# A change to a kernel

A Trainium2 kernel in raw Bass. Each change is traced through the code before it is run; then its result is given, and at the end why.

## The inputs

The reference program's inputs, by name, type and shape:

~~~text
x: float32 [4, 512, 128]
ctx_1024: float32 [4, 77, 128]
mask_1xSxS2_ff0: float32 [1, 512, 77]
L0_attn_wq: float32 [128, 128]
L0_attn_bq: float32 [128]
L0_attn_wk: float32 [128, 128]
L0_attn_bk: float32 [128]
L0_attn_wv: float32 [128, 128]
L0_attn_bv: float32 [128]
L0_attn_wo: float32 [128, 128]
L0_attn_bo: float32 [128]
L0_xattn_Wq: float32 [128, 128]
L0_xattn_bq: float32 [128]
L0_xattn_Wk: float32 [128, 128]
L0_xattn_bk: float32 [128]
L0_xattn_Wv: float32 [128, 128]
L0_xattn_bv: float32 [128]
L0_xattn_Wo: float32 [128, 128]
L0_xattn_bo: float32 [128]
L0_ffn_gate_w: float32 [128, 8]
L0_ffn_gate_b: float32 [8]
L0_ffn_w1: float32 [8, 128, 1024]
L0_ffn_b1: float32 [8, 1024]
L0_ffn_w2: float32 [8, 512, 128]
L0_ffn_b2: float32 [8, 128]
L1_attn_wq: float32 [128, 128]
L1_attn_bq: float32 [128]
L1_attn_wk: float32 [128, 128]
L1_attn_bk: float32 [128]
L1_attn_wv: float32 [128, 128]
L1_attn_bv: float32 [128]
L1_attn_wo: float32 [128, 128]
L1_attn_bo: float32 [128]
L1_xattn_kernel_q: float32 [128, 128]
L1_xattn_bias_q: float32 [128]
L1_xattn_kernel_k: float32 [128, 128]
L1_xattn_bias_k: float32 [128]
L1_xattn_kernel_v: float32 [128, 128]
L1_xattn_bias_v: float32 [128]
L1_ffn_w1: float32 [512, 128]
L1_ffn_conv_w: float32 [512, 1, 3]
L1_ffn_conv_b: float32 [512]
L1_ffn_w2: float32 [128, 512]
~~~

## The kernel

This version passes the check below. Parts that the changes do not touch are left out, as marked.

~~~python
from contextlib import ExitStack
import math
import numpy as np
import concourse.bass as bass
from concourse import mybir
from concourse.alu_op_type import AluOpType as ALU
ACT = mybir.ActivationFunctionType
AX = mybir.AxisListType
F32 = mybir.dt.float32
BF16 = mybir.dt.bfloat16
I32 = mybir.dt.int32
U32 = mybir.dt.uint32
P = 128
NB, S, D = 4, 512, 128
QT = S // P
NT = NB * QT
NH, HD = 16, 8
SC = 77
HG = 4
UNITS = NH // HG
# ... lines 21 to 26 left out
NE, FF = 8, 512
# ... lines 28 to 32 left out
VW = 32
# ... lines 34 to 36 left out
Q_RUNS = ((0, 3, 0, True), (3, 2, 1, True), (5, 1, 2, True))
K_RUNS = ((0, 3, 0, False), (3, 2, 0, False), (5, 1, 0, False))
def wait(e, sem, value):
    if isinstance(value, int) and value <= 0:
# ... lines 41 to 46 stand in the diff
        self.kt = -(-keys // P)
        self.kp = min(keys, P)
        self.first = UN * order
        def item(q, n_q, h, n_h, n):
            return range(q, q + n_q), range(h, h + 2 * n_h - 1, 2), n
        if keys < P:
            self.items = [item(q, 2, j, 2, keys) for j in (1, 0) for q in range(0, QT, 2)]
        elif causal:
            self.items = [item(0, 1, 1, 2, P), item(1, 1, 1, 2, 2 * P), item(0, 1, 0, 2, P),
# ... lines 56 to 62 left out
A0, X0, A1 = Attention("A0", 0, 0, S, True), Attention("X0", 1, 1, SC, False), Attention("A1", 3, 2, S, False)
ATTS = (A0, X0, A1)
STREAMS = (range(0, 2 * UN), range(2 * UN, 3 * UN))
def layer(g):
    return ATTS[g // UN]
def batch(g):
    return g % UN // UNITS
def last_of_stream(g):
    return (2 if g < 2 * UN else 3) * UN - 1
def chunk_at(g):
    return sum(layer(u).kt for u in range(g))
def maxima_beside(g, c):
# ... lines 75 to 77 left out
    items, kt = layer(g + 2).items, layer(g).kt
# ... lines 79 to 111 left out
def qf_read_by(a, b, z):
    if a is X0 or b == 0:
        return split_number(a, b, 0 if a is A1 else z)
    return split_number(a, b - 1, z) + 1
def stacked_by(a, b, z):
    if z == 0:
        return 16 * RUNS * (NB * a.order + b + 1)
    return 16 * RUNS * (b + 1 if a is A0 else NB + 1 if a is X0 else NB + 2 + b)
def build(nc, d, out):
    es = ExitStack()
    with es:
        def sb(name, shape, dt=F32):
            return es.enter_context(nc.sbuf_tensor(name, shape, dt))
        def ps(name, shape, dt=F32):
# ... lines 126 to 133 stand in the diff
        xs = sb("x_sb", [P, NT, D])
        stats = sb("stats", [P, QT, 6])
        mv = sb("mv", [P, QT, 2])
        var = sb("var", [P, QT])
        rstd = sb("rstd", [P, QT])
        mhalf = sb("mhalf", [P, QT])
        xn = sb("xn", [P, QT, D])
        xnT = sb("xnT", [P, 2, S])
        ident = sb("ident", [P, P])
        identb = sb("identb", [P, P], BF16)
        ones_row = sb("ones_row", [1, P])
        pair_q, even_q = sb("pair_q", [P, 2 * P], BF16), sb("even_q", [P, 2 * P], BF16)
        behind_pair, behind_even = sb("behind_pair", [P, 2 * P], BF16), sb("behind_even", [P, 2 * P], BF16)
        parts = sb("parts", [P, 2, 3, S], BF16)
        rest = sb("rest", [P, 2, S])
        vraw = sb("vraw", [P, NT, D])
        vx = sb("vx", [P, NB, D])
        stk = sb("stk", [P, UNITS, 2, 2, S], BF16)
        fill = sb("fill", [P, 2, S], BF16)
        vsl = sb("vsl", [P, UNITS, QT, HG, VW])
        mx = sb("mx", [P, 2, 2, 2, QT])
        neg = sb("neg", [P, 2, 2, 2, 2, QT], BF16)
        negT = sb("negT", [8 * QT, 2, P], BF16)
        probs = sb("probs", [P, 2, HG, S])
        oT = sb("oT", [P, 2, S])
        rec = sb("rec", [P, QT, HG])
        otok = sb("otok", [P, 2, QT, D])
        okT = sb("okT", [P, S])
        wts = {}
        for a in ATTS:
            wts[a.name] = {k: sb(f"{a.name}_{k}", [P, D]) for k in ("wq", "wk", "wv", "wo")}
            wts[a.name] |= {k: sb(f"{a.name}_{k}", [P, 1]) for k in ("bq", "bk", "bv")}
            wts[a.name] |= {"bo": sb(f"{a.name}_bo", [P, D])}
        wsw = [sb(f"A0_w{k}_swapped", [P, D]) for k in "qk"]
        bsw = [sb(f"A0_b{k}_swapped", [P, 1]) for k in "qk"]
        cos_sin = sb("cos_sin", [P, 2, S])
        qf = cos_sin
        ctxT = sb("ctxT", [P, NB * SC])
# ... lines 172 to 179 left out
        before = sb("before", [P, P], BF16)
# ... lines 181 to 203 left out
        xw = {k: sb(f"X1_{k}", [P, D]) for k in ("wq", "wk", "wv")}
        xb_ = {k: sb(f"X1_{k}", [P, 1]) for k in ("bq", "bk")}
# ... lines 206 to 217 left out
        onesf = sb("onesf", [P, P])
        f_amax, f_scale, f_back = sb("f_amax", [P, QT]), sb("f_scale", [P, QT]), sb("f_back", [P, QT])
        f_xT = stk[:].rearrange("p u z h n -> p (u z h n)").bitcast(F32)[:, 0:NB * (S + 2)].rearrange("p (b n) -> p b n", b=NB)
        f_cur = sb("f_cur", [P, 2, P + 2])
# ... lines 222 to 231 stand in the diff
        scr_kx = nc.dram_tensor("stack_kx", [NH, HD, GR, NB, SC], BF16).ap()
        s_x0, s_x = sem("s_x0"), sem("s_x")
        s_w, s_later, s_experts = sem("s_w"), sem("s_later"), sem("s_experts")
        s_padded, s_padb = sem("s_padded"), sem("s_padb")
        s_fill, s_filled0, s_filled = sem("s_fill"), sem("s_filled0"), sem("s_filled")
        s_const = sem("s_const")
        s_stat, s_aggr, s_var, s_rstd = sem("s_stat"), sem("s_aggr"), sem("s_var"), sem("s_rstd")
        s_xn = sem("s_xn")
        s_out = sem("s_out")
# ... lines 241 to 247 stand in the diff
        def x_tile(t, n=1):
            return xs[:, bass.ds(t, n), :]
        def tile_of(t):
            return xs[:, t, :]
        def take_wait(e):
            e.memset(dve_step[:], 0.0)
        def moments_dve(e, ln, b):
# ... lines 255 to 257 left out
            else:
                e.wait_ge(*x_at[(ln - 1, b)])
            wait(e, s_xn, n)
# ... lines 261 to 268 left out
            e.tensor_scalar(var[:], mv[:, :, 1], EPS, None, ALU.add).then_inc(s_var, 1)
        def normalise(e, ln, b):
            n = 4 * ln + b
            e.wait_ge(s_rstd, n + 1)
            if n:
                e.wait_ge(*turned_at[n - 1])
# ... lines 275 to 278 left out
        def normed_dve(e, ln, b, kept=False):
# ... lines 280 to 282 left out
        def paced_dve(e, ln, first, second, kept=False):
            def normed(b):
# ... lines 285 to 288 left out
            for b in range(0, NB - 2):
                first(b)
                normed(b + 1)
                moments_dve(e, ln, b + 2)
                second(b)
            first(NB - 2)
            normed(NB - 1)
            second(NB - 2)
            first(NB - 1)
            second(NB - 1)
# ... lines 299 to 328 stand in the diff
            for b in range(0, NB - 2):
                first(b)
                norm(b + 1)
                second(b)
            first(NB - 2)
            norm(NB - 1)
            second(NB - 2)
            first(NB - 1)
# ... lines 337 to 339 left out
        def heads(h):
            return h % 2, h // 2
        def rows_of(j):
# ... lines 343 to 358 stand in the diff
                    j, pp = heads(h)
                    r = rows_of(j)
                    o = bank[:, at:at + keys]
                    at += keys
                    mm = e.matmul(o, stk[r, slot, 0, pp, qt * P:(qt + 1) * P], stk[r, slot, 1, pp, 0:keys],
                                  start=True, stop=not a.causal)
                    if a.causal:
# ... lines 366 to 388 stand in the diff
            e.wait_ge(s["neg_hi"], g + 1)
# ... lines 390 to 406 stand in the diff
            a, slot, b = layer(g), g % UNITS, batch(g)
            e.wait_ge(s["stacked_q"], stacked_by(a, b, 0))
            e.wait_ge(s["stacked_k"], stacked_by(a, b, 1))
            if g >= UNITS:
                e.wait_ge(s["scores"], 2 * chunk0[g - UNITS + 1])
            hh = slice(slot * HG, (slot + 1) * HG)
            e.dma_start(stk[:, slot, 0], scr[a.name][0, b, hh].rearrange("(i j) d t n -> (j d t) i n", j=2))\
                .then_inc(s["slot"][slot], 16)
            if a is X0:
                e.dma_start(stk[:, slot, 1, :, 0:SC], scr_kx[hh, :, :, b, :].rearrange("(i j) d t n -> (j d t) i n", j=2))\
                    .then_inc(s["slot"][slot], 16)
            else:
                e.dma_start(stk[:, slot, 1], scr[a.name][1, b, hh].rearrange("(i j) d t n -> (j d t) i n", j=2))\
                    .then_inc(s["slot"][slot], 16)
        def values_pool(e, g):
            a, slot, b = layer(g), g % UNITS, batch(g)
# ... lines 423 to 429 stand in the diff
                value_wait(e, a, b)
                i = e.tensor_copy(vsl[:, slot, :, :, 0:HD],
                                  vraw[:, QT * b:QT * (b + 1), slot * HG * HD:(slot + 1) * HG * HD]
                                  .rearrange("p t (h d) -> p t h d", h=HG))
            i.then_inc(s["values"], 1)
        def value_wait(e, a, b):
            if a is A0:
                e.wait_ge(s["up_act"], b + 1)
# ... lines 438 to 444 stand in the diff
                e.wait_ge(s["shifted"][slot], 16 * (g // UNITS + 1))
            q0 = a.first_query(kt)
# ... lines 447 to 458 stand in the diff
            return (kt if layer(g).kt > 1 else g) % 2
        def exp_act(e, g, kt, j):
            a = layer(g)
            n = S - a.first_query(kt)
            e.wait_ge(s["scores"], 2 * (chunk0[g] + kt) + j + 1)
            if j == 0:
# ... lines 465 to 535 stand in the diff
            else:
                e.wait_ge(s_later, 16 * len(later))
            e.wait_ge(s_xn, 4 * a.ln + b + 1)
            xb = x_tile(4 * b, QT)
            e.tensor_tensor(xb, xb, wts[a.name]["bo"][:].unsqueeze(1).to_broadcast([P, QT, D]), ALU.add)\
# ... lines 541 to 589 stand in the diff
            if step == 0:
# ... lines 591 to 597 stand in the diff
            elif step == 1:
                e.wait_ge(s["part1"], n + 1)
                e.tensor_tensor(rest[:, z, 0:k], src, parts[:, z, 0, 0:k], ALU.subtract).then_inc(s["rest"], 1)
            elif step == 2:
                e.wait_ge(s["rest"], n + 1)
                e.tensor_copy(parts[:, z, 1, 0:k], rest[:, z, 0:k]).then_inc(s["part2"], 1)
            else:
                e.wait_ge(s["part2"], n + 1)
                e.tensor_tensor(parts[:, z, 2, 0:k], rest[:, z, 0:k], parts[:, z, 1, 0:k], ALU.subtract)\
                    .then_inc(s["part3"], 1)
        def stack_sp(e, a, b, z):
            e.wait_ge(s["part3"], split_number(a, b, z) + 1)
# ... lines 610 to 614 left out
            for first, rows, part, same in (K_RUNS if z else Q_RUNS):
                src = parts[:, z, part:part + (1 if same else rows), 0:n]
                if same and rows > 1:
                    src = src.to_broadcast([P, rows, n])
                e.dma_start(to[:, first:first + rows, :], src).then_inc(s["stacked_k" if z else "stacked_q"], 16)
        def beside_pe(e, g, place, part):
            task, a, b = BESIDE.get((g, place), (None, None, None))
            if task == "turn" and part == 0:
                norm_pe(e, a.ln, b)
            elif task == "q":
                stage_q_pe(e, a, b, 0, part)
            elif task == "k":
                stage_q_pe(e, a, b, 1, part)
            elif task == "v":
                stage_v_pe(e, a, b, part)
            elif task == "merge" and part == 0:
                merge_pe(e, a, b)
            elif task == "proj":
                proj_pe(e, a, b, part)
# ... lines 634 to 645 left out
        def beside_dve(e, g, place):
            task, a, b = BESIDE.get((g, place), (None, None, None))
            if task == "proj":
                proj_dve(e, a, b)
        def beside_pool(e, g, step):
            if g in NORM_IN:
# ... lines 652 to 654 left out
                elif step == 1:
                    normalise(e, a.ln, b)
                elif step == 2:
                    bias_pool(e, a, b)
            if g in SPLIT_IN:
# ... lines 660 to 666 stand in the diff
                for i in range(4):
                    for k in beside[i]:
# ... lines 669 to 749 stand in the diff
                    beside_act(e, g, "b")
                if c == 3:
                    beside_act(e, g, "c")
# ... lines 753 to 758 stand in the diff
                neg_pool(e, g + 2)
            if g < last_of_stream(g):
                values_pool(e, g + 1)
            if a.kt == 1:
                for step in range(4):
                    beside_pool(e, g, step)
# ... lines 765 to 772 stand in the diff
                weights_sp(e, g)
            if g == W_PIECES:
                parts_out_sp(e)
            if g == W_PIECES + 1:
                e.wait_ge(m["zeroed"], 1)
# ... lines 778 to 791 stand in the diff
        def end_dve(e, g):
            if layer(g) is X0:
                finish_dve(e, g - 1)
            finish_dve(e, g)
            proj_dve(e, layer(g), NB - 1)
        up_banks = [bank_st[0][:, 0], bank_st[0][:, 1], bank_st[1][:, 0], bank_st[1][:, 1]]
        def roped(z):
            return probs[:, 1, z]
        def stage0_pe(e, b):
            x, w = turned_x(e, 0, b), wts["A0"]
            for i, t in enumerate((w["wq"], wsw[0], w["wk"], wsw[1])):
                wait(e, s["up_dve"], 4 * (b - 1) + i + 1)
                e.matmul(up_banks[i], t[:], x, start=True, stop=True).then_inc(s["up_in"], 1)
            wait(e, s["up_act"], b)
            for j in range(QT):
                i = e.matmul(bank_pv[:, j * D:(j + 1) * D], x[:, j * P:(j + 1) * P], w["wv"][:], start=True, stop=True)
            i.then_inc(s["up_in"], 1)
            xnT_free[b] = (s["up_in"], 5 * (b + 1))
        def stage0_dve(e, b):
            for z in range(2):
                e.wait_ge(s["up_in"], 5 * b + 2 * z + 1)
                wait(e, s["roped"], 2 * (b - 1) + z + 1)
                e.scalar_tensor_tensor(probs[:, 0, z], up_banks[2 * z], wts["A0"]["bk" if z else "bq"][:], cos_sin[:, 0],
                                       ALU.add, ALU.mult).then_inc(s["up_dve"], 1)
                e.wait_ge(s["up_in"], 5 * b + 2 * z + 2)
                e.scalar_tensor_tensor(probs[:, 0, 2 + z], up_banks[2 * z + 1], bsw[z][:], cos_sin[:, 1],
                                       ALU.add, ALU.mult).then_inc(s["up_dve"], 1)
        def rest0_dve(e, b):
            for z in range(2):
                n = 2 * b + z
                e.wait_ge(s["part1"], n + 1)
                wait(e, s["part3"], n - 1)
                e.tensor_tensor(rest[:, z], roped(z), parts[:, z, 0], ALU.subtract).then_inc(s["rest"], 1)
        def roped_pool(e, b):
            for z in range(2):
                e.wait_ge(s["up_dve"], 4 * b + 2 * z + 2)
                wait(e, s["rest"], 2 * (b - 1) + z + 1)
                e.tensor_tensor(roped(z), probs[:, 0, z], probs[:, 0, 2 + z], ALU.add).then_inc(s["roped"], 1)
        def part3_pool(e, b):
            for z in range(2):
                e.wait_ge(s["part2"], 2 * b + z + 1)
                wait(e, s["stacked_k" if z else "stacked_q"], 16 * RUNS * b)
                e.tensor_tensor(parts[:, z, 2], rest[:, z], parts[:, z, 1], ALU.subtract).then_inc(s["part3"], 1)
        def stage0_act(e, b):
            e.wait_ge(s["up_in"], 5 * (b + 1))
            e.copy(vraw[:, QT * b:QT * (b + 1)].rearrange("p q d -> p (q d)"), bank_pv[:]).then_inc(s["up_act"], 1)
# ... lines 838 to 1066 left out
            e.tensor_scalar(small["tiles"][:], small["count"][:], -0.5 + 0.5 / P, ROUND, ALU.add, ALU.add)\
# ... lines 1068 to 1074 left out
            e.tensor_tensor(small["base"][:], small["cum"][:], small["count"][:], ALU.subtract).then_inc(m["base"], 1)
# ... lines 1076 to 1079 left out
            e.scalar_tensor_tensor(place[:], small["base"][:].unsqueeze(1).to_broadcast([P, NT, NE]),
                                   float(P), bank_max[0][:, 0:NT * NE].rearrange("p (t n) -> p t n", n=NE),
                                   ALU.mult, ALU.add).then_inc(m["place"], 1)
# ... lines 1083 to 1164 left out
        def moe_pe(e, ln):
# ... lines 1166 to 1192 left out
            def turn(k, loaded):
                e.wait_ge(m["tile_in"][k], loaded)
                e.transpose(bank_misc[:, 0:P], x_in[:, k], ident[:]).then_inc(m["xT"], 1)
            def hidden(t, k, ex, z):
# ... lines 1197 to 1201 left out
                mm = e.matmul(o, onesb[:], b1p[:, bass.ds(ex * (2 * FF) + z * FF, FF)], start=False, stop=True)
                if z == 1:
                    mm.then_inc(m["hidden"], 1)
            def turn_act(t):
                e.wait_ge(m["act"], t + 1)
                for c in range(FC):
                    mm = e.transpose(t_bank[:, c * P:(c + 1) * P], act[:, c * P:(c + 1) * P], ident[:])
# ... lines 1209 to 1221 left out
            first = experts(0)[0]
            for z in range(2):
                hidden(0, 0, first, z)
            def step(t, n, ex):
                k = n % 2
                more = not isinstance(t, int)
# ... lines 1228 to 1327 left out
        def cross_dve(e, ln):
# ... lines 1329 to 1331 left out
            def scores(b):
# ... lines 1333 to 1337 left out
                e.tensor_reduce(x_neg[:], x_lg[:], AX.X, ALU.max, negate=True).then_inc(c["neg"], 1)
# ... lines 1339 to 1375 left out
        def ffn_dve(e, ln):
# ... lines 1377 to 1426 left out
            def add(t, b, j):
# ... lines 1428 to 1446 left out
        def ffn_pe(e, ln):
# ... lines 1448 to 1456 left out
            def conv(t, j):
                e.wait_ge(f["cur"], t + 1)
                bank = bank_max[j % 2][:]
# ... lines 1460 to 1593 left out
        def _(e):
# ... lines 1595 to 1611 left out
            e.affine_select(out=ident[:], in_=ident[:], compare_op=ALU.is_equal, fill=0.0, base=0,
                            pattern=[[-1, P]], channel_multiplier=1)
            e.affine_select(out=before[:], in_=onesb[:], compare_op=ALU.is_gt, fill=0.0, base=0,
                            pattern=[[1, P]], channel_multiplier=-1)
# ... lines 1616 to 1621 left out
            for t, op, base in ((pair_q, ALU.is_ge, 0), (even_q, ALU.is_equal, 0), (behind_pair, ALU.is_ge, -2),
                                (behind_even, ALU.is_equal, -1)):
                i = e.affine_select(out=t[:], in_=t[:], compare_op=op, fill=0.0, base=base,
                                    pattern=[[1, 2 * P]], channel_multiplier=-2)
            i.then_inc(s_const, 1)
            e.wait_ge(s_const, 3)
            e.affine_select(out=pair_q[:], in_=pair_q[:], compare_op=ALU.is_ge, fill=0.0, base=1,
                            pattern=[[-1, 2 * P]], channel_multiplier=2).then_inc(s_const, 1)
# ... lines 1630 to 1659 left out
    for name, src in (("A0", "L0_attn_"), ("A1", "L1_attn_")):
# ... lines 1661 to 1692 left out
~~~

## The check

Each version is built for the chip and then run in the instruction-level simulator with its race detector on. The run must end, and the outputs must be finite and agree with the reference within bounds. A version can fail by a data race, a semaphore race, a deadlock, NaN or inf, wrong values, a read of memory that it has not written, or a refusal by the build. The simulator fills memory that was never written with NaN and refuses most reads of bytes that still belong to an earlier tile. The race detector takes semaphore waits and drains, with what follows from them, as order. Queue order serves between TensorE's matmuls and transposes, except in the row-tile case below; on another engine it does not order a compute instruction's write after an earlier compute instruction's read, whatever the distance. It also counts as data races, when nothing orders them, two engines on one PSUM bank and 32-partition quadrant, reads included; two matmuls from different row tiles of one tiling mode into one bank and quadrant; and two Pool instructions in which different Q7 cores both read or both write the same 16 partitions, the cores being counted from each operand's start partition. A wait on an engine's compute instruction covers its earlier compute instructions. Most reads of SBUF or PSUM bytes last written under another tensor's name are refused, padding included.

## Change 1, to the kernel above

~~~diff
--- before.py
+++ after.py
@@ -41,6 +41,7 @@
         return
     e.wait_ge(sem, value)
 SLOT_DMAS = 2
+TURNS = 3
 class Attention:
     def __init__(self, name, ln, order, keys, causal):
         self.name, self.ln, self.order, self.keys, self.causal = name, ln, order, keys, causal
@@ -126,8 +127,10 @@
             return es.enter_context(nc.psum_tensor(name, shape, dt))
         def sem(name):
             return es.enter_context(nc.semaphore(name))
-        s = {n: sem(f"att_{n}") for n in """misc_in misc_out up_in up_dve up_act part1 rest part2 part3 roped
-            stacked_q stacked_k values max_in max_out neg_hi neg scores probs pv pv_out reciprocal biased""".split()}
+        s = {n: sem(f"att_{n}") for n in """up_in up_dve up_act part1 rest part2 part3 roped
+            stacked_q stacked_k values neg_hi neg scores probs masked pv pv_out reciprocal biased""".split()}
+        s["filled"] = [sem(f"filled{i}") for i in range(TURNS)]
+        s["emptied"] = [sem(f"emptied{i}") for i in range(TURNS)]
         s["slot"] = [sem(f"slot{i}") for i in range(UNITS)]
         s["shifted"] = [sem(f"shifted{i}") for i in range(UNITS)]
         chunk0 = [chunk_at(g) for g in range(3 * UN + 1)]
@@ -222,10 +225,10 @@
         f_h, f_hm = probs[:, 0, 0:2], probs[:, 0, 2:4]
         f_hq, f_hT = parts[:, 0, 0:2], parts[:, 1, 0:2]
         f_hmax, f_hscale, f_hback = sb("f_hmax", [P, 2]), sb("f_hscale", [P, 2]), sb("f_hback", [P, 2])
-        bank_max = [ps(f"bank_max{i}", [P, S]) for i in range(2)]
+        bank_turn = [ps(f"bank_turn{i}", [P, S]) for i in range(TURNS)]
+        bank_max, bank_misc = bank_turn[0:2], bank_turn[2]
         bank_st = [ps(f"bank_st{i}", [P, 2, S]) for i in range(2)]
         bank_pv = ps("bank_pv", [P, S])
-        bank_misc = ps("bank_misc", [P, S])
         scr_xn = nc.dram_tensor("routed_tokens", [MT * P, D], F32).ap()
         scr_y = nc.dram_tensor("expert_outputs", [MT * P, D], F32).ap()
         scr = {a.name: nc.dram_tensor(f"stack_{a.name}", [2, NB, NH, HD, GR, S], BF16).ap() for a in ATTS}
@@ -241,7 +244,7 @@
         s_zero, s_pin, s_p, s_b1p, s_xq = sem("s_zero"), sem("s_pin"), sem("s_p"), sem("s_b1p"), sem("s_xq")
         x_done = {n: sem(f"{n}_x") for n in ("M0", "X1", "F1")}
         block = es.enter_context(nc.Block())
-        misc_no, max_no = {}, {}
+        place_no, jobs = {}, [0] * TURNS
         turned_at, xnT_free, x_at = {}, {}, {}
         for b in range(NB):
             x_at |= {(2, b): (x_done["M0"], b + 1), (4, b): (x_done["X1"], b + 1)}
@@ -299,30 +302,50 @@
         def norm_pool(e, ln, b):
             e.wait_ge(s_var, 4 * ln + b + 1)
             e.tensor_tensor(rstd[:], var[:], mhalf[:], ALU.pow).then_inc(s_rstd, 1)
-        def take_misc(e, key):
-            misc_no[key] = len(misc_no)
-            wait(e, s["misc_out"], misc_no[key])
-        def misc_filled(e, key):
-            e.wait_ge(s["misc_in"], misc_no[key] + 1)
-        def misc_emptied(e, key):
-            e.wait_ge(s["misc_out"], misc_no[key] + 1)
+        taken, away = [0], [0] * TURNS
+        last_take = [-TURNS + i for i in range(TURNS)]
+        OPEN = 10 ** 6
+        def take_bank(e, key, i=None, out=0):
+            if i is None:
+                there = [k for k in range(TURNS) if away[k] <= taken[0]] or [k for k in range(TURNS) if away[k] < OPEN]
+                i = min(there, key=lambda k: last_take[k])
+            taken[0] += 1
+            last_take[i], away[i] = taken[0], out if out == OPEN else taken[0] + out
+            place_no[key] = (i, jobs[i])
+            jobs[i] += 1
+            wait(e, s["emptied"][i], place_no[key][1])
+            return bank_turn[i]
+        def close_bank(key, out):
+            away[place_no[key][0]] = taken[0] + out
+        def bank_of(key):
+            return bank_turn[place_no[key][0]]
+        def filled(key):
+            i, n = place_no[key]
+            return s["filled"][i], n + 1
+        def emptied(key):
+            i, n = place_no[key]
+            return s["emptied"][i], n + 1
+        def is_filled(key):
+            return s["filled"][place_no[key][0]]
+        def is_emptied(key):
+            return s["emptied"][place_no[key][0]]
         def norm_pe(e, ln, b):
             n = 4 * ln + b
             e.wait_ge(s_xn, n + 1)
-            take_misc(e, ("turn", n))
+            bank = take_bank(e, ("normed", n), None if ln in (A0.ln, X0.ln, A1.ln) else 2, out=3)
             for j in range(QT):
-                i = e.transpose(bank_misc[:, j * P:(j + 1) * P], xn[:, j, :], ident[:])
-            i.then_inc(s["misc_in"], 1)
-            turned_at[n] = (s["misc_in"], misc_no[("turn", n)] + 1)
+                i = e.transpose(bank[:, j * P:(j + 1) * P], xn[:, j, :], ident[:])
+            i.then_inc(is_filled(("normed", n)), 1)
+            turned_at[n] = filled(("normed", n))
         def norm_act(e, ln, b):
             n = 4 * ln + b
-            misc_filled(e, ("turn", n))
+            e.wait_ge(*filled(("normed", n)))
             if n > 1:
                 e.wait_ge(*xnT_free[n - 2])
-            e.copy(xnT[:, n % 2], bank_misc[:]).then_inc(s["misc_out"], 1)
+            e.copy(xnT[:, n % 2], bank_of(("normed", n))[:]).then_inc(is_emptied(("normed", n)), 1)
         def turned_x(e, ln, b):
             n = 4 * ln + b
-            misc_emptied(e, ("turn", n))
+            e.wait_ge(*emptied(("normed", n)))
             return xnT[:, n % 2]
         def between(e, norm, first, second):
             norm(0)
@@ -343,16 +366,12 @@
             return slice(HR * j, HR * (j + 1))
         def half(t, j):
             return t[rows_of(j), P * j:P * (j + 1)]
-        def take_max(e, key):
-            n = max_no[key] = len(max_no)
-            wait(e, s["max_out"], n - 1)
-            return bank_max[n % 2]
         def max_pe(e, g, m):
             a, slot = layer(g), g % UNITS
             tiles, hs, keys = a.items[m]
             if m == 0:
                 e.wait_ge(s["slot"][slot], 16 * SLOT_DMAS * (g // UNITS + 1))
-            bank = take_max(e, (g, m))
+            bank = take_bank(e, (g, m))
             at = 0
             for qt in tiles:
                 for h in hs:
@@ -366,23 +385,23 @@
                         o = o[:, qt * P:(qt + 1) * P]
                         e.matmul(o, half(pair_q, j), half(behind_pair, j), start=False, stop=False)
                         mm = e.matmul(o, half(even_q, j), half(behind_even, j), start=False, stop=True)
-            mm.then_inc(s["max_in"], 1)
+            mm.then_inc(is_filled((g, m)), 1)
         def max_dve(e, g, m):
             a = layer(g)
             tiles, hs, keys = a.items[m]
             k = len(tiles) * len(hs)
-            n = max_no[(g, m)]
             if m == 0:
                 wait(e, s["neg"], g - 1)
-            e.wait_ge(s["max_in"], n + 1)
+            e.wait_ge(*filled((g, m)))
             o = mx[:, g % 2, hs.start % 2, hs.start // 2:hs.start // 2 + len(hs), tiles.start:tiles.stop]
             e.tensor_reduce(o.rearrange("p h q -> p q h"),
-                            bank_max[n % 2][:, 0:k * keys].rearrange("p (q h k) -> p q h k", q=len(tiles), h=len(hs)),
-                            AX.X, ALU.max, negate=True).then_inc(s["max_out"], 1)
+                            bank_of((g, m))[:, 0:k * keys].rearrange("p (q h k) -> p q h k", q=len(tiles), h=len(hs)),
+                            AX.X, ALU.max, negate=True).then_inc(is_emptied((g, m)), 1)
         def neg_pool(e, g):
-            e.wait_ge(s["max_out"], max_no[(g, len(layer(g).items) - 1)] + 1)
+            for m in range(len(layer(g).items) - TURNS, len(layer(g).items)):
+                e.wait_ge(*emptied((g, m)))
             if g > 1:
-                e.wait_ge(s["max_in"], max_no[("turn", g - 2)] + 1)
+                e.wait_ge(*filled(("turn", g - 2)))
             src = mx[:, g % 2].rearrange("p j h q -> p j (h q)")
             of = neg[:, g % 2].rearrange("p j c h q -> p j c (h q)")
             e.tensor_copy(of[:, :, 0], src).then_inc(s["neg_hi"], 1)
@@ -390,17 +409,17 @@
             e.tensor_tensor(of[:, :, 1], src, of[:, :, 0], ALU.subtract).then_inc(s["neg"], 1)
         def turn_pe(e, g):
             e.wait_ge(s["neg"], g + 1)
-            bank = take_max(e, ("turn", g))
+            bank = take_bank(e, ("turn", g))
             e.transpose(bank[:].bitcast(BF16)[0:8 * QT, 0:P], neg[:, g % 2].rearrange("p j c h q -> p (j c h q)"),
-                        identb[:]).then_inc(s["max_in"], 1)
+                        identb[:]).then_inc(is_filled(("turn", g)), 1)
         def turn_dve(e, g):
-            n = max_no[("turn", g)]
-            e.wait_ge(s["max_in"], n + 1)
+            e.wait_ge(*filled(("turn", g)))
             if g > 1:
                 e.wait_ge(s["shifted"][(g - 2) % UNITS], 16 * ((g - 2) // UNITS + 1))
-            e.tensor_copy(negT[:, g % 2, :], bank_max[n % 2][:].bitcast(BF16)[0:8 * QT, 0:P]).then_inc(s["max_out"], 1)
+            e.tensor_copy(negT[:, g % 2, :], bank_of(("turn", g))[:].bitcast(BF16)[0:8 * QT, 0:P])\
+                .then_inc(is_emptied(("turn", g)), 1)
         def shift_sp(e, g):
-            e.wait_ge(s["max_out"], max_no[("turn", g)] + 1)
+            e.wait_ge(*emptied(("turn", g)))
             e.dma_start(stk[TERMS:P:P // (2 * SHIFT), g % UNITS, 0].rearrange("r h n -> r (h n)"),
                         negT[:, g % 2, :]).then_inc(s["shifted"][g % UNITS], 16)
         def load_sp(e, g):
@@ -423,7 +442,7 @@
             if g >= UNITS:
                 e.wait_ge(s["pv"], chunk0[g - UNITS + 1])
             if a is X0:
-                misc_emptied(e, ("v", X0, 0))
+                e.wait_ge(*emptied(("v", X0.ln, 0)))
                 i = e.tensor_copy(vsl[0:SC, slot, 0, :, 0:HD],
                                   vx[0:SC, b, slot * HG * HD:(slot + 1) * HG * HD].rearrange("p (h d) -> p h d", h=HG))
             else:
@@ -438,7 +457,7 @@
             elif b < 2:
                 e.wait_ge(s["up_act"], NB + 3 * (b + 1))
             else:
-                misc_emptied(e, ("v", A1, b))
+                e.wait_ge(*emptied(("v", A1.ln, b)))
         def scores_pe(e, g, kt, i):
             a, slot, j, pp = layer(g), g % UNITS, i // 2, i % 2
             if kt == 0 and i == 0:
@@ -447,12 +466,8 @@
             if pp == 0:
                 wait(e, s["probs"], 2 * (chunk0[g] + kt - 1) + j + 1)
             r = rows_of(j)
-            o = bank_st[j][0:a.kp, pp, 0:S - q0]
-            mm = e.matmul(o, stk[r, slot, 1, pp, kt * P:kt * P + a.kp], stk[r, slot, 0, pp, q0:S],
-                          start=True, stop=not a.causal)
-            if a.causal:
-                e.matmul(o[:, 0:P], half(behind_pair, j), half(pair_q, j), start=False, stop=False)
-                mm = e.matmul(o[:, 0:P], half(behind_even, j), half(even_q, j), start=False, stop=True)
+            mm = e.matmul(bank_st[j][0:a.kp, pp, 0:S - q0], stk[r, slot, 1, pp, kt * P:kt * P + a.kp],
+                          stk[r, slot, 0, pp, q0:S], start=True, stop=True)
             if pp == 1:
                 mm.then_inc(s["scores"], 1)
         def probs_of(g, kt):
@@ -465,71 +480,86 @@
                 wait(e, s["pv"], chunk0[g] + kt - 1)
             e.activation(probs[0:a.kp, probs_of(g, kt), j:HG:2, 0:n], bank_st[j][0:a.kp, :, 0:n], ACT.Exp,
                          scale=1 / math.sqrt(HD)).then_inc(s["probs"], 1)
-        def pv_pe(e, g, kt, part):
+        def mask_pool(e, g, kt, j):
+            n = 2 * (chunk0[g] + kt) + j
+            e.wait_ge(s["probs"], n + 1)
+            o = probs[:, probs_of(g, kt), j:HG:2, 0:P]
+            e.affine_select(out=o, in_=o, compare_op=ALU.is_ge, fill=0.0, base=0, pattern=[[0, 2], [1, P]],
+                            channel_multiplier=-1).then_inc(s["masked"], 1)
+        def pv_pe(e, g, kt):
             a, slot = layer(g), g % UNITS
             n = chunk0[g] + kt
             q0 = a.first_query(kt)
-            mid = (S - q0) // 2 if S - q0 > 2 * P else S - q0
-            cols = slice(0, mid) if part == 0 else slice(mid, S - q0)
-            if cols.start == cols.stop:
-                return
-            if part == 0:
-                if kt == 0:
-                    e.wait_ge(s["values"], g + 1)
-                    wait(e, s["pv_out"], g)
-                e.wait_ge(s["probs"], 2 * n + 2)
+            if kt == 0:
+                e.wait_ge(s["values"], g + 1)
+                wait(e, s["pv_out"], g)
+            e.wait_ge(s["masked"] if a.causal else s["probs"], 2 * n + 2)
             for h in range(HG):
-                mm = e.matmul(bank_pv[VW * h:VW * (h + 1), q0 + cols.start:q0 + cols.stop], vsl[0:a.kp, slot, kt, h, :],
-                              probs[0:a.kp, probs_of(g, kt), h, cols], start=(kt == 0 and part == 0), stop=(kt == a.kt - 1),
+                mm = e.matmul(bank_pv[VW * h:VW * (h + 1), q0:S], vsl[0:a.kp, slot, kt, h, :],
+                              probs[0:a.kp, probs_of(g, kt), h, 0:S - q0], start=(kt == 0), stop=(kt == a.kt - 1),
                               skip_group_check=True)
-            if cols.stop == S - q0:
-                mm.then_inc(s["pv"], 1)
+            mm.then_inc(s["pv"], 1)
+        def last_pv_pe(e, g):
+            pv_pe(e, g, layer(g).kt - 1)
         def pv_out_act(e, g):
             e.wait_ge(s["pv"], chunk0[g + 1])
             if g > 1:
-                misc_filled(e, ("finish", g - 2))
+                e.wait_ge(*filled(("finish", g - 2)))
             e.copy(oT[:, g % 2], bank_pv[:]).then_inc(s["pv_out"], 1)
         def finish_pe(e, g):
             e.wait_ge(s["pv_out"], g + 1)
-            take_misc(e, ("finish", g))
+            bank = take_bank(e, ("finish", g), out=1)
             for j in range(QT):
-                i = e.transpose(bank_misc[:, j * P:(j + 1) * P], oT[:, g % 2, j * P:(j + 1) * P], ident[:])
-            i.then_inc(s["misc_in"], 1)
+                i = e.transpose(bank[:, j * P:(j + 1) * P], oT[:, g % 2, j * P:(j + 1) * P], ident[:])
+            i.then_inc(is_filled(("finish", g)), 1)
         def finish_dve(e, g):
             hg, of = g % UNITS, g // UNITS
-            misc_filled(e, ("finish", g))
-            src = bank_misc[:].rearrange("p (q h c) -> p q h c", q=QT, h=HG)
+            e.wait_ge(*filled(("finish", g)))
+            if g:
+                e.wait_ge(*emptied(("finish", g - 1)))
+            src = bank_of(("finish", g))[:].rearrange("p (q h c) -> p q h c", q=QT, h=HG)
             e.reciprocal(rec[:], src[:, :, :, HD]).then_inc(s["reciprocal"], 1)
             e.wait_ge(s["reciprocal"], g + 1)
             if hg == 0 and of > 1:
-                misc_filled(e, ("merge", ATTS[(of - 2) // NB], (of - 2) % NB))
+                e.wait_ge(*filled(("merge", of - 2)))
             e.tensor_tensor(otok[:, of % 2, :, hg * HG * HD:(hg + 1) * HG * HD].rearrange("p q (h c) -> p q h c", h=HG),
                             src[:, :, :, 0:HD], rec[:].unsqueeze(3).to_broadcast([P, QT, HG, HD]),
-                            ALU.mult).then_inc(s["misc_out"], 1)
+                            ALU.mult).then_inc(is_emptied(("finish", g)), 1)
         def merge_pe(e, a, b):
-            misc_emptied(e, ("finish", a.first + UNITS * b + UNITS - 1))
-            take_misc(e, ("merge", a, b))
+            of = NB * a.order + b
+            for u in range(UNITS):
+                e.wait_ge(*emptied(("finish", UNITS * of + u)))
+            bank = take_bank(e, ("merge", of), out=3)
             for j in range(QT):
-                i = e.transpose(bank_misc[:, j * P:(j + 1) * P], otok[:, b % 2, j, :], ident[:])
-            i.then_inc(s["misc_in"], 1)
+                i = e.transpose(bank[:, j * P:(j + 1) * P], otok[:, b % 2, j, :], ident[:])
+            i.then_inc(is_filled(("merge", of)), 1)
         def merge_act(e, a, b):
-            misc_filled(e, ("merge", a, b))
-            e.activation(okT[:], bank_misc[:], ACT.Identity, bias=wts[a.name]["bv"][:]).then_inc(s["misc_out"], 1)
+            of = NB * a.order + b
+            e.wait_ge(*filled(("merge", of)))
+            if of:
+                e.wait_ge(*filled(("proj", of - 1)))
+            e.activation(okT[:], bank_of(("merge", of))[:], ACT.Identity, bias=wts[a.name]["bv"][:])\
+                .then_inc(is_emptied(("merge", of)), 1)
         def proj_pe(e, a, b, part):
+            of = NB * a.order + b
             if part == 0:
-                misc_emptied(e, ("merge", a, b))
-                take_misc(e, ("proj", a, b))
-                x_at[(a.ln, b)] = (s["misc_out"], misc_no[("proj", a, b)] + 1)
+                e.wait_ge(*emptied(("merge", of)))
+                take_bank(e, ("proj", of), out=OPEN)
+                x_at[(a.ln, b)] = emptied(("proj", of))
+            bank = bank_of(("proj", of))
             for j in (2 * part, 2 * part + 1):
-                i = e.matmul(bank_misc[:, j * D:(j + 1) * D], okT[:, j * P:(j + 1) * P], wts[a.name]["wo"][:],
+                i = e.matmul(bank[:, j * D:(j + 1) * D], okT[:, j * P:(j + 1) * P], wts[a.name]["wo"][:],
                              start=True, stop=True)
             if part == 1:
-                i.then_inc(s["misc_in"], 1)
+                i.then_inc(is_filled(("proj", of)), 1)
+                close_bank(("proj", of), 2)
         def proj_dve(e, a, b):
-            misc_filled(e, ("proj", a, b))
-            e.wait_ge(s["biased"], NB * a.order + b + 1)
+            of = NB * a.order + b
+            e.wait_ge(*filled(("proj", of)))
+            e.wait_ge(s["biased"], of + 1)
             xb = x_tile(4 * b, QT)
-            e.tensor_tensor(xb, xb, bank_misc[:].rearrange("p (q d) -> p q d", q=QT), ALU.add).then_inc(s["misc_out"], 1)
+            e.tensor_tensor(xb, xb, bank_of(("proj", of))[:].rearrange("p (q d) -> p q d", q=QT), ALU.add)\
+                .then_inc(is_emptied(("proj", of)), 1)
         def bias_pool(e, a, b):
             if a is A0:
                 e.wait_ge(s_w, 16 * len(loads))
@@ -541,49 +571,53 @@
                 .then_inc(s["biased"], 1)
         def stage_q_pe(e, a, b, z, part):
             n = 4 * a.ln + b
-            key = ("qk"[z], a, b)
+            key = ("qk"[z], a.ln, b)
             if a is X0 and z:
                 if part == 0:
-                    take_misc(e, key)
-                    e.matmul(bank_misc[:, 0:NB * SC], wts["X0"]["wk"][:], ctxT[:], start=True, stop=True).then_inc(s["misc_in"], 1)
+                    bank = take_bank(e, key, out=3)
+                    e.matmul(bank[:, 0:NB * SC], wts["X0"]["wk"][:], ctxT[:], start=True, stop=True).then_inc(is_filled(key), 1)
                 return
             if part == 0:
                 turned_x(e, a.ln, b)
-                take_misc(e, key)
+                take_bank(e, key, out=OPEN)
             cols = slice(0, S // 2) if part == 0 else slice(S // 2, S)
-            i = e.matmul(bank_misc[:, cols], wts[a.name]["wk" if z else "wq"][:], xnT[:, n % 2, cols], start=True, stop=True)
+            i = e.matmul(bank_of(key)[:, cols], wts[a.name]["wk" if z else "wq"][:], xnT[:, n % 2, cols], start=True, stop=True)
             if part == 1:
-                i.then_inc(s["misc_in"], 1)
+                i.then_inc(is_filled(key), 1)
+                close_bank(key, 3)
                 if a is X0:
-                    xnT_free[n] = (s["misc_in"], misc_no[key] + 1)
+                    xnT_free[n] = filled(key)
         def stage_v_pe(e, a, b, part):
             n = 4 * a.ln + b
-            key = ("v", a, b)
+            key = ("v", a.ln, b)
             if part == 0:
-                take_misc(e, key)
+                take_bank(e, key, out=OPEN)
+            bank = bank_of(key)
             for j in (2 * part, 2 * part + 1):
                 if a is X0:
-                    i = e.matmul(bank_misc[0:SC, j * D:(j + 1) * D], ctxT[:, j * SC:(j + 1) * SC], wts["X0"]["wv"][:],
+                    i = e.matmul(bank[0:SC, j * D:(j + 1) * D], ctxT[:, j * SC:(j + 1) * SC], wts["X0"]["wv"][:],
                                  start=True, stop=True)
                 else:
-                    i = e.matmul(bank_misc[:, j * D:(j + 1) * D], xnT[:, n % 2, j * P:(j + 1) * P], wts[a.name]["wv"][:],
+                    i = e.matmul(bank[:, j * D:(j + 1) * D], xnT[:, n % 2, j * P:(j + 1) * P], wts[a.name]["wv"][:],
                                  start=True, stop=True)
             if part == 1:
-                i.then_inc(s["misc_in"], 1)
+                i.then_inc(is_filled(key), 1)
+                close_bank(key, 3)
                 if a is A1:
-                    xnT_free[n] = (s["misc_in"], misc_no[key] + 1)
+                    xnT_free[n] = filled(key)
         def stage_q_act(e, a, b, z):
-            n = NB * SC if a is X0 and z else S
-            misc_filled(e, ("qk"[z], a, b))
+            n, key = NB * SC if a is X0 and z else S, ("qk"[z], a.ln, b)
+            e.wait_ge(*filled(key))
             e.wait_ge(s["rest"], qf_read_by(a, b, z))
-            e.activation(qf[:, z, 0:n], bank_misc[:, 0:n], ACT.Identity, bias=wts[a.name]["bk" if z else "bq"][:])\
-                .then_inc(s["misc_out"], 1)
+            e.activation(qf[:, z, 0:n], bank_of(key)[:, 0:n], ACT.Identity, bias=wts[a.name]["bk" if z else "bq"][:])\
+                .then_inc(is_emptied(key), 1)
         def stage_v_act(e, a, b):
-            misc_filled(e, ("v", a, b))
+            key = ("v", a.ln, b)
+            e.wait_ge(*filled(key))
             if a is X0:
-                e.copy(vx[0:SC].rearrange("p b d -> p (b d)"), bank_misc[0:SC]).then_inc(s["misc_out"], 1)
+                e.copy(vx[0:SC].rearrange("p b d -> p (b d)"), bank_of(key)[0:SC]).then_inc(is_emptied(key), 1)
             else:
-                e.copy(vraw[:, QT * b:QT * (b + 1)].rearrange("p q d -> p (q d)"), bank_misc[:]).then_inc(s["misc_out"], 1)
+                e.copy(vraw[:, QT * b:QT * (b + 1)].rearrange("p q d -> p (q d)"), bank_of(key)[:]).then_inc(is_emptied(key), 1)
         def split_pool(e, a, b, z, step):
             n, k = split_number(a, b, z), NB * SC if a is X0 and z else S
             src = qf[:, z, 0:k]
@@ -591,7 +625,7 @@
                 if a is A1 and b < 2:
                     e.wait_ge(s["up_act"], NB + 3 * b + z + 1)
                 else:
-                    misc_emptied(e, ("qk"[z], a, b))
+                    e.wait_ge(*emptied(("qk"[z], a.ln, b)))
                 e.wait_ge(s["stacked_k" if z else "stacked_q"],
                           stacked_by(a, b, z) - 16 * RUNS)
                 e.tensor_copy(parts[:, z, 0, 0:k], src).then_inc(s["part1"], 1)
@@ -660,7 +694,6 @@
                 split_pool(e, *SPLIT_IN[g], step)
         def unit_pe(e, g):
             a, u = layer(g), finished_in(g)
-            more = g < last_of_stream(g)
             first = g == STREAMS[0].start or g == STREAMS[1].start
             for c in range(a.kt):
                 beside = maxima_beside(g, c)
@@ -669,81 +702,77 @@
                         max_pe(e, g + 2, k)
                     scores_pe(e, g, c, i)
                     if a is X0:
-                        if i == 0 and u is not None:
-                            finish_pe(e, u)
-                        if i == 1 and not first:
-                            pv_pe(e, g - 1, layer(g - 1).kt - 1, 0)
-                            pv_pe(e, g - 1, layer(g - 1).kt - 1, 1)
-                        if i == 2:
-                            beside_pe(e, g, "a", 0)
-                        if i == 3:
-                            if more:
-                                turn_pe(e, g + 1)
-                            beside_pe(e, g, "a", 1)
                         continue
                     if i == 0:
                         if c == 0:
                             beside_pe(e, g, "a", 0)
-                        if c == 1 and more:
-                            turn_pe(e, g + 1)
+                        if c == 1:
+                            for t in turned_in(g):
+                                turn_pe(e, t)
                         if c == 2 and u is not None:
                             finish_pe(e, u)
                         if c == 3:
                             beside_pe(e, g, "c", 0)
-                    if i == (1 if a.causal else 3):
+                    if i == (3 if a.causal else 2):
+                        if c:
+                            pv_pe(e, g, c - 1)
+                        elif not first:
+                            last_pv_pe(e, g - 1)
+                    if i == 3:
                         if c == 0:
                             beside_pe(e, g, "a", 1)
                         if c == 1:
                             beside_pe(e, g, "b", 0)
                         if c == 3:
                             beside_pe(e, g, "c", 1)
-                    if i == (2 if a.causal else 1):
-                        if c:
-                            pv_pe(e, g, c - 1, 0)
-                        elif not first:
-                            pv_pe(e, g - 1, layer(g - 1).kt - 1, 0)
-                    if i == (3 if a.causal else 2):
-                        if c:
-                            pv_pe(e, g, c - 1, 1)
-                        elif not first:
-                            pv_pe(e, g - 1, layer(g - 1).kt - 1, 1)
+            if a is X0:
+                if g == X0.first:
+                    turn_pe(e, g + 1)
+                last_pv_pe(e, g - 1)
+                if u is not None:
+                    finish_pe(e, u)
+                beside_pe(e, g, "a", 0)
+                beside_pe(e, g, "a", 1)
+                if g + 2 <= last_of_stream(g):
+                    turn_pe(e, g + 2)
         def unit_dve(e, g):
             a, u = layer(g), finished_in(g)
-            more = g < last_of_stream(g)
             for c in range(a.kt):
                 beside = maxima_beside(g, c)
                 for i in range(4):
                     for k in beside[i]:
                         max_dve(e, g + 2, k)
-                    if a is X0:
-                        if i == 0 and u is not None:
-                            finish_dve(e, u)
-                        if i == 3:
-                            if more:
-                                turn_dve(e, g + 1)
-                            beside_dve(e, g, "a")
-                    elif i == 0:
+                    if a is not X0 and i == 0:
                         if c == 1:
-                            if more:
-                                turn_dve(e, g + 1)
-                            beside_dve(e, g, "a")
+                            for t in turned_in(g):
+                                turn_dve(e, t)
                         if c == 2 and u is not None:
                             finish_dve(e, u)
+                if a is not X0 and c == 0:
+                    beside_dve(e, g, "a")
+            if a is X0:
+                if g == X0.first:
+                    turn_dve(e, g + 1)
+                if u is not None:
+                    finish_dve(e, u)
+                beside_dve(e, g, "a")
+                if g + 2 <= last_of_stream(g):
+                    turn_dve(e, g + 2)
             if g in MOMENTS_IN:
                 after, b = MOMENTS_IN[g]
                 if after is A1:
                     combine_dve(e, 2, b)
                 moments_dve(e, after.ln, b)
+        def turned_in(g):
+            return [g + 1] if g < last_of_stream(g) else []
         def unit_act(e, g):
             a = layer(g)
             first = g == STREAMS[0].start or g == STREAMS[1].start
             for c in range(a.kt):
                 exp_act(e, g, c, 0)
-                if c == 0 and not first and not a.causal:
-                    pv_out_act(e, g - 1)
                 exp_act(e, g, c, 1)
                 if c == 0:
-                    if not first and a.causal:
+                    if not first:
                         pv_out_act(e, g - 1)
                     beside_act(e, g, "a")
                 if c == 1:
@@ -753,6 +782,9 @@
         def unit_pool(e, g):
             a = layer(g)
             for c in range(a.kt):
+                if a.causal:
+                    mask_pool(e, g, c, 0)
+                    mask_pool(e, g, c, 1)
                 if a.kt > 1:
                     beside_pool(e, g, c)
             if g + 2 <= last_of_stream(g):
@@ -765,8 +797,11 @@
         def unit_sp(e, g):
             if UNITS <= g % (2 * UN) + 3 and g + 3 <= last_of_stream(g):
                 load_sp(e, g + 3)
-            if g < last_of_stream(g):
-                shift_sp(e, g + 1)
+            if layer(g) is not X0 or g == X0.first:
+                for t in turned_in(g):
+                    shift_sp(e, t)
+            if layer(g) is X0 and g + 2 <= last_of_stream(g):
+                shift_sp(e, g + 2)
             if g - 1 in SPLIT_IN:
                 stack_sp(e, *SPLIT_IN[g - 1])
             if g < W_PIECES:
@@ -778,14 +813,15 @@
                 e.dma_start(scr_xn.rearrange("(t p) d -> p t d", p=P), zero[:].unsqueeze(1).to_broadcast([P, MT, D]))\
                     .then_inc(s_zero, 16)
         def end_pe(e, g):
-            pv_pe(e, g, layer(g).kt - 1, 0)
-            pv_pe(e, g, layer(g).kt - 1, 1)
+            last_pv_pe(e, g)
             if layer(g) is X0:
                 finish_pe(e, g - 1)
             finish_pe(e, g)
             merge_pe(e, layer(g), NB - 1)
             for part in range(2):
                 proj_pe(e, layer(g), NB - 1, part)
+            for i in range(TURNS):
+                e.wait_ge(s["emptied"][i], jobs[i])
         def end_act(e, g):
             pv_out_act(e, g)
             merge_act(e, layer(g), NB - 1)
~~~

### Trace

1. Hunks, in order.
- `TURNS = 3`. Semaphores `misc_in/out` and `max_in/out` go; `masked`, `filled[3]` and `emptied[3]` come.
- PSUM: `bank_turn[0..2]`, of which `bank_max` is 0 and 1 and `bank_misc` is 2.
- `place_no, jobs` replace `misc_no, max_no`; `take_bank`, `close_bank` and lookups replace the take functions.
- `norm_*`, `max_*`, `neg_pool`, `turn_*`, `shift_sp`, `values_pool`, `value_wait`: new keys and semaphores.
- `scores_pe`: the causal mask matmuls go. `mask_pool`: Pool zeroes `probs` after the exp. `pv_pe`: one part, waits on `masked`.
- finish, merge, proj, q, k and v stages: rotating banks, and added waits for `rec` and `okT`.
- `unit_*`: pv moves to i=3 (causal) or i=2; in X0 the turn runs for g+2.
- `end_pe`: waits until all three banks are empty.

2. PSUM space: 3 + 4 (`bank_st`, two of two banks) + 1 = 8 banks, as before. Semaphores: four go and seven come, net +3. The total is not visible, so the limit cannot be checked.

3. Does the rotation order every reuse? The k-th job of bank i waits `emptied[i] >= k` on PE before its first write. Each job has one `filled` increment, by PE, and one `emptied` increment, by its reader. Job k+1 is not filled until `emptied[i]` is k+1, so the increments of DVE and ACT on one semaphore come in a fixed order although the engines differ. No wait can be met by the wrong job.

4. Row tiles: a max item uses `hs` of one j, hence one 64-row tile. A different row tile, or a 128-row transpose, gets the same bank only after the previous job is emptied, which a DVE or ACT read reports. Two row tiles never write one bank unordered. `bank_st[j]` stays one bank set per j.

5. Open jobs: "a" opens at c=0, i=0 and closes at i=3; "c" does so in c=3. With `away = OPEN`, max items go to the other two banks, and the list comprehension is not empty. `OPEN` also keeps `bank_of(key)` valid across parts. "b" has part 0 only, as before, so it is a one-part task.

6. Is the reader order the same as the PE order? In a causal unit PE issues max at each i, turn at c=1, finish at c=2; `unit_dve` follows the same order. proj part 1 comes at c=0, i=3, after that max, and DVE runs `beside_dve` after the loop over i. In X0: max items, turn(17) when g=16, finish, beside, turn(g+2), alike on both. No inversion on DVE.

7. ACT: exp(g,0,0), exp(g,0,1), `pv_out_act(g-1)`, then "a". PE reaches `last_pv_pe(g-1)` at c=0, i=3 after the last score of that chunk, before "a" part 1. In X0 it comes after the scores. So `pv_out` is reached without needing later PE work.

8. Mask meaning: `scores_pe` puts keys on partitions and queries on columns. `affine_select` keeps where 0·h + q − p >= 0, so query >= key, and fills 0. Block 0:P is the diagonal one because it starts at `q0`. The output is [P,2,P], matching `[[0,2],[1,P]]`. The operand is SBUF fp32 on GpSimd, which is legal. The row maxima still use the masked scores in `max_pe`, so an unmasked future score may exceed the maximum. Could exp overflow? That needs about 88 after scaling by 1/sqrt(8); normalised inputs are far from it on ordinary weights.

9. Mask ordering. `mask_pool` n = 2·chunk + j waits `probs >= n+1`. First: n=0 waits 1. Last of A0: chunk 63, j=1, n=127 waits 128. pv of chunk 0 waits `masked >= 2`; of chunk 63, 128. A0 is the first layer, so the count matches chunks; X0 and A1 wait on `probs`. Columns beyond P are covered since Pool waited for both exps. The exp of chunk n+2 waits `pv`, which covers both masks. The two masks write disjoint heads and each core its own partitions.

10. Can the mask stall Pool into a cycle? Pool order in A0: mask(g,c,0), mask(g,c,1), `beside_pool(g,c)`, for c=0..3, then neg(g+2), values(g+1). PE needs masked(g,c−1) at c, i=3. turn(g+1) in unit g needs neg(g+1) from the end of Pool unit g−1, behind mask(g−1,3), whose exp needs scores of unit g−1 only. That closes. mask(g,1) stands behind `beside_pool(g,0)`. A cycle would come if step 0 of unit g waited on PE, DVE or ACT work late in the same unit, such as a "c" task or the moments at the end of `unit_dve`. `BESIDE`, `SPLIT_IN`, `NORM_IN` and `MOMENTS_IN` are left out, so this cannot be decided here. `stack_sp` uses `SPLIT_IN[g - 1]`, a style of placing consumers one unit later.

11. `stage_q_act` at "a" waits `rest` of an earlier split of the same z; in A0 that would hang if that split ran in the same unit's step 1 or later. Successive splits of one z belong to different batches, so this is unlikely on the printed lines.

12. X0 turns: unit 15 turns 16; unit 16 turns 17 and 18; unit 17 turns 19; unit 29 turns 31; units 30 and 31 none. SP shifts the same list. neg(18) waits filled turn 16, met in unit 15; `turn_dve(18)` waits shifted of 16, issued in SP unit 15. shift(18) writes slot 2 after load(18) and after the max reads, through neg and turn. In Pool, neg(g+2) precedes the X0 split steps, so PE's turn(g+2) does not wait on them.

13. `neg_pool` waits the last three items: X0 has m = 1, 2, 3. DVE's last increment covers the earlier ones, so every `mx` part has landed.

14. Removed waits: in finish and merge the single misc queue implied order between jobs. `rec` is now protected by `emptied(("finish", g - 1))`, `okT` by `filled(("proj", of - 1))`, `otok` by all four finish waits, `oT` by the finish two back. `xnT_free` and `x_at` still name the last reader.

15. Leaving the streams: `end_pe` waits `emptied[i] >= jobs[i]` for all three, so the later fixed uses of `bank_max` and `bank_misc` start clean. Norms of other layers take bank 2 explicitly. A1's norms may take bank 0 or 1 after the experts; they depend on the combined x, which follows the expert outputs. The expert bank readers are left out.

16. Weighing: no printed line gives a fault. The riskiest new access is the in-place mask between exp and pv, closed by `e.wait_ge(s["masked"] if a.causal else s["probs"], 2 * n + 2)`. The residual doubt is a hang through Pool's new waits under the hidden tables. The forecast is a pass.

Verdict before the run: it passes the check (chance of passing: 77 in 100).

### Result

The version passed the check. It also gave the right result on a Trainium2 chip.

## Why change 1 passed

A near version failed with a data race:

~~~text
PsumBankConflict: PSUM bank conflict (core 0): DVE READ(bank_turn1) and the earlier PE WRITE(bank_turn1) both use PSUM bank 1, partitions 0-31, and nothing orders them: the earlier instruction is PE instruction #3516 and engine DVE is only synchronized with PE instructions through #3515.
Prior Instruction I-7629 :  PE Matmult out=[dt.float32@bank_turn1_set:[[512, 128], [1, 308]]] in=[dt.float32@ctxT_set:[[308, 128], [1, 308]], dt.float32@X1_wk_set:[[128, 128], [1, 128]]] start_tensor_calc=True stop_tensor_calc=True tile_size=(128, 128) tile_position=(0, 0)  update:S[X1_k_proj]++1
[cut]
~~~

From that version to this one:

~~~diff
--- before.py
+++ after.py
@@ -821,4 +821,6 @@
             for part in range(2):
                 proj_pe(e, layer(g), NB - 1, part)
+            for i in range(TURNS):
+                e.wait_ge(s["emptied"][i], jobs[i])
         def end_act(e, g):
             pv_out_act(e, g)
~~~

The easiest break is at the end of a stream. Before the change `proj_pe` always wrote `bank_misc`, so its DVE reader never met a later fixed write into `bank_max`. With `take_bank`, the last `proj` may sit in any of three banks, while later code writes these banks by fixed name and without `take_bank`.

The near version lacked `e.wait_ge(s["emptied"][i], jobs[i])` in `end_pe`. Its message pairs a DVE read of `bank_turn1` with PE instruction #3516, a matmul of `ctxT` and `X1_wk` into bank 1, with DVE ordered against PE only through #3515. The DVE read is not named. Likely it is `proj_dve` of the last batch, which waits on the `filled` increment of the `proj` matmuls just before.

The added loop holds PE until each bank's jobs have all been emptied. `jobs[i]` is the count when PE's code is built, and each job has one `emptied` increment, so the value is exact.

The deciding rule is in the message and the check: two engines on one bank and quadrant need an order, reads included. The Trainium skill's PSUM page states that such a pair raises a collision error on the chip when the two accesses happen at the same time. The near version on a chip: not run.

The trace in hindsight. The forecast was right. Step 15 decided it: it names the `end_pe` wait and the later fixed bank uses. Step 16 ranks the mask as riskiest instead, though the near version broke at the bank hand-over.

Step 7, "PE reaches `last_pv_pe(g-1)` at c=0, i=3", is false for A1: `(3 if a.causal else 2)` puts it at i=2, before the last score.

Step 10, "whose exp needs scores of unit g−1 only", is false: `exp_act` at j=0 also waits `s["pv"]` at `chunk0[g] + kt - 1`; those are products of unit g−1 or earlier, so no cycle follows.

Step 14's "`xnT_free` and `x_at` still name the last reader" is false for `x_at`: it names the `emptied` increment of `proj_dve`, which writes x. The order it gives is the one that the next layer's moments need.

Steps 10 and 11 rested on left-out tables, and step 8's overflow bound was a guess. The pass settles these for the tested inputs. It also settles step 2's semaphore count.

To carry over. When fixed PSUM banks become a rotating pool, check each place where later code writes those banks by fixed name: the writer must first wait until every pool job in them has been read out.
